# A change to a kernel

A Trainium2 kernel in raw Bass. Each change is traced through the code before it is run; then its result is given, and at the end why.

## The inputs

The reference program's inputs, by name, type and shape:

~~~text
x: float32 [8, 128, 256]
ctx_2048: float32 [8, 128, 256]
g_xattn: float32 [2]
g_ffn: float32 [2]
L0_xattn_ssm_kernel: float32 [16, 256]
L0_xattn_D: float32 [16]
L0_ffn_base_W: float32 [256, 256]
L0_ffn_router_W: float32 [32, 256]
L0_ffn_A: float32 [64, 256]
L0_ffn_B: float32 [256, 64]
L0_ffn_biases: float32 [64]
L1_xattn_wq: float32 [256, 256]
L1_xattn_bq: float32 [256]
L1_xattn_wkv: float32 [512, 256]
L1_xattn_bkv: float32 [512]
L1_xattn_wp: float32 [256, 256]
L1_xattn_bp: float32 [256]
L1_ffn_gate: float32 [8, 256]
L1_ffn_expert_bias: float32 [8]
L1_ffn_w1: float32 [8, 128, 256]
L1_ffn_w2: float32 [8, 256, 128]
L1_ffn_w3: float32 [8, 128, 256]
L1_ffn_shared_w1: float32 [128, 256]
L1_ffn_shared_w2: float32 [256, 128]
L1_ffn_shared_w3: float32 [128, 256]
~~~

## The kernel

This version passes the check below. Parts that the changes do not touch are left out, as marked.

~~~python
from contextlib import ExitStack
import concourse.bass as bass
from concourse import mybir
F32 = mybir.dt.float32
BF16 = mybir.dt.bfloat16
ALU = mybir.AluOpType
ACT = mybir.ActivationFunctionType
AX = mybir.AxisListType
P = 128
VW = 32
NB = 8
DM = 256
NH0, HD0 = 16, 8
NL = DM // P
NH1, HD1 = 16, 16
NR, RP, TOPK = 64, 2, 8
NE, HID = 8, 128
GT = 4
# ... lines 19 to 23 left out
ROUND = 1.5 * 2.0 ** 23
# ... lines 25 to 27 left out
RING = 6
XS = 8
ROWS_AT = {1: (4,), 2: (5,), 3: (6,), 4: (7,), 6: (8,), 7: (9,), 8: (10,), 9: (11, 12), 10: (13,), 11: (14,), 12: (15,)}
D_AT, BIAS_AT = 0, NH0
BV_AT = BIAS_AT + NR
BP_AT = BV_AT + DM
EB_AT = BP_AT + DM
G_AT = EB_AT + NE
ROWS = G_AT + 4
class Steps:
    def __init__(self, eng, sem):
        self.eng, self.sem, self.n = eng, sem, 0
    def mark(self, ins):
        ins.then_inc(self.sem, 1)
        self.n += 1
    def wait(self):
        self.eng.wait_ge(self.sem, self.n)
def build(nc, x, ctxr, kern, consts, rows, cols, wff, bt, wkv, wqp, gate, w1, w3, w2, sw1, sw3, sw2, out):
    with ExitStack() as ctx:
        def sb(name, shape, dt=F32):
            return ctx.enter_context(nc.sbuf_tensor(name, shape, dt))
        def sem(name):
            return ctx.enter_context(nc.semaphore(name))
        PS = ctx.enter_context(nc.psum_tensor("PS", [P, 8, 512], F32))
        X = sb("X", [P, NB, DM])
        CT = sb("CT", [P, NL, NB, P])
        T_R = sb("T_R", [P, NH0 * 2 * P])
# ... lines 55 to 58 left out
        QT = sb("QT", [P, NL, NB, P])
        CON = sb("CON", [P, 2 * P + 2])
        ROW = sb("ROW", [P, ROWS])
        COL = sb("COL", [P, 4])
# ... lines 63 to 65 left out
        WQP = sb("WQP", [P, 4, DM])
        IDB = sb("IDB", [P, P], BF16)
        KP = sb("KP", [NH0, 384])
        lagged = nc.dram_tensor("lagged", [NH0, 384], F32).ap()
        TG = sb("TG", [P, 4])
# ... lines 71 to 75 left out
        EPSC = sb("EPSC", [P, 1])
        HALFM = sb("HALFM", [P, 1])
        WS = sb("WS", [P, 4])
        WR = sb("WR", [P, 4])
        SWPB = sb("SWPB", [P, DM])
        BPG = sb("BPG", [P, DM])
        ONES = sb("ONES", [P, P])
        SM = sb("SM", [P, 512])
        I = CON[:, 0:P]
        T = T_R[:, :].rearrange("p (h c) -> p h c", h=NH0)
        J = CON[:, P:2 * P]
        KV = R1[:, 0:RING * 1024].rearrange("p (s c n) -> p s c n", s=RING, c=NL * NB)
        PR = R2[:, :].rearrange("p (c i h j) -> p c i h j", c=NL * NB, i=8, h=NH0)
        MASK = CON[:, 2 * P:2 * P + 2]
        def carve(region, at=0):
            at = [at]
            def take(n, dt=F32):
                a = at[0]
                words = n if dt is F32 else n // 2
                at[0] += words
# ... lines 96 to 114 left out
        V = t(NB * NH1 * VW).rearrange("p (b h d) -> p b h d", b=NB, h=NH1)
# ... lines 116 to 123 left out
        XPB = t(NB * DM).rearrange("p (b d) -> p b d", b=NB)
        Z0 = XPB
        t = carve(R3)
        WQI = t(4 * DM, BF16).rearrange("p (w k n) -> p w k n", w=2, k=NL)
        WQT = t(4 * DM).rearrange("p (a n) -> p a n", a=4)
        WQB = t(4 * DM, BF16).rearrange("p (a n) -> p a n", a=4)
        DG = t(2 * P).rearrange("p (a n) -> p a n", a=2)
# ... lines 131 to 149 left out
        MX = QT[:, :, :, :].rearrange("p a b n -> p (a b n)").rearrange("p (b d) -> p b d", b=NB)
# ... lines 151 to 158 left out
        AM, AS, AR = SM[:, 0:8], SM[:, 8:16], SM[:, 16:24]
        OM, OS, OR = SM[:, 24:32], SM[:, 32:40], SM[:, 40:48]
        MX1 = SM[:, 48:48 + 32].rearrange("p (a k) -> p a k", a=2)
        RO = SM[:, 80:80 + 32].rearrange("p (a k) -> p a k", a=2)
        take = carve(SM, 112)
        GE, GE1, GS, GM = (take(GT * NE).rearrange("p (b n) -> p b n", b=GT) for _ in range(4))
        GR, GL = (take(GT * NS).rearrange("p (b n) -> p b n", b=GT) for _ in range(2))
        GG = take(NB * NE).rearrange("p (b n) -> p b n", b=NB)
        L = {n: sem("ld_" + n) for n in ("x0", "x1", "kern", "lag", "g", "ctx", "ctx1", "k0", "k1", "k2", "k3", "con", "row", "col", "wff", "bt", "wkv",
                                         "wqp", "gate", "w1", "w3", "w2", "sw1", "sw3", "sw2")}
        ln0 = sem("ln0")
        gates = sem("gates")
        tanh = sem("tanh")
        rstd0 = sem("rstd0")
        z0 = sem("z0")
# ... lines 174 to 179 stand in the diff
        kv_d, kv_p = sem("kv_d"), sem("kv_p")
        conv = sem("conv")
        fold = sem("fold")
# ... lines 183 to 189 stand in the diff
        ktr, kev = sem("ktr"), sem("kev")
        vtr, vev = sem("vtr"), sem("vev")
        isum = sem("isum")
        x1 = sem("x1")
        f_ln, f_rs, f_z = (sem(n) for n in (
            "f_ln",
            "f_rs",
            "f_z"))
        f_tr, f_zt, f_mm = (sem(n) for n in (
            "f_tr",
            "f_zt",
            "f_mm"))
        f_ex, f_rt, f_mt, f_me, f_lo, x2 = (sem(n) for n in (
            "f_ex",
            "f_rt",
# ... lines 205 to 208 left out
        ones_s = sem("ones_s")
        v_ones = sem("v_ones")
        v_b = sem("v_b")
        xpb = sem("xpb")
        v_dg = sem("v_dg")
# ... lines 214 to 248 left out
            "m_z",
            "m_tr",
            "m_zt",
            "m_gl",
            "m_ge",
            "m_gt"))
        e_xb, e_h, e_si, e_ht, e_acc = (sem(n) for n in (
            "e_xb",
            "e_h",
            "e_si",
            "e_ht",
            "e_acc"))
        m_rp = sem("m_rp")
        e_xa, e_xd = sem("e_xa"), sem("e_xd")
# ... lines 263 to 270 stand in the diff
        LATE = 3
        MGT = 2 * GT + 4
        block = ctx.enter_context(nc.Block())
# ... lines 274 to 281 stand in the diff
                                     k[:, :, 0:4].unsqueeze(3).to_broadcast([P, hi - lo, 4, 8]),
                                     k.unsqueeze(2).to_broadcast([P, hi - lo, 4, 8]), ALU.mult)
        def lower(eng, h, lo=0, hi=AB):
            k = CTH[:, lo:hi, HD0 * h + 4:HD0 * h + 8]
            return eng.tensor_tensor(KV[:, h % RING, lo:hi, 32:48].rearrange("p c (i j) -> p c i j", i=4),
                                     k.unsqueeze(3).to_broadcast([P, hi - lo, 4, 4]),
                                     k.unsqueeze(2).to_broadcast([P, hi - lo, 4, 4]), ALU.mult)
        def f_bank(b):
            return 5 if b == NB - 1 else 2 + b % 2
        def v_bank(b):
            return 5 if b < NB - 2 else 4
        def a_bank(b):
            return 4 if b < 2 else 6
        def o_bank(b):
# ... lines 296 to 299 left out
        LOG = 512 - GT * NE
        TC = [0, 2, 4, 10, NH0]
        PLAIN = 2
        UNITS = NG * (NE + 1)
        HALF = DM
# ... lines 305 to 311 left out
        def _(sp):
            def lags(n, src):
                lo, hi = TC[n], TC[n + 1]
                sp.dma_start(T[:, lo:hi, :], bass.AP(src.tensor, lo * 384, [[1, P], [384, hi - lo], [1, 2 * P]])
                             ).then_inc(L["k%d" % n], 16)
            def rows_in(n):
                sp.dma_start(X[:, GT * n:GT * n + GT, :], x[:, GT * n:GT * n + GT, :]).then_inc(L["x%d" % n], 16)
            rows_in(0)
            rows_in(1)
            sp.dma_start(CT[:, 0, :, :], ctxr[:, 0, :, :]).then_inc(L["ctx"], 16)
            lags(0, kern)
            sp.dma_start(CT[:, 1, :, :], ctxr[:, 1, :, :]).then_inc(L["ctx1"], 16)
            sp.wait_ge(L["lag"], 16)
# ... lines 325 to 327 left out
            sp.dma_start(WKV[:, :, :], wkv).then_inc(L["wkv"], 16)
            sp.dma_start(WFF[:, :, :], wff).then_inc(L["wff"], 16)
            sp.dma_start(BT[:, :], bt).then_inc(L["bt"], 16)
            sp.dma_start(WST[:, 0, :].rearrange("p (k e n) -> p k e n", k=NL, e=NE), w1).then_inc(L["w1"], 16)
            sp.dma_start(WST[:, 1, :].rearrange("p (k e n) -> p k e n", k=NL, e=NE), w3).then_inc(L["w3"], 16)
            sp.wait_ge(wcast, 1)
            sp.dma_start(WST[:, 0, :].rearrange("p (e n) -> p e n", e=NE), w2).then_inc(L["w2"], 16)
            for name, dst, src in (("gate", GW, gate), ("sw1", SW1, sw1), ("sw3", SW3, sw3)):
                sp.dma_start(dst, src).then_inc(L[name], 16)
            sp.dma_start(SW2, sw2).then_inc(L["sw2"], 16)
# ... lines 338 to 351 left out
                store(b)
            sp.wait_ge(stored, 16 * NB)
        @block.gpsimd
        def _(pool):
            nc.gpsimd.memset(ONES[:, :], 1.0).then_inc(ones_s, 1)
            nc.gpsimd.memset(HALFM[:, :], -0.5).then_inc(ones_s, 1)
            nc.gpsimd.memset(EPSC[:, :], EPS).then_inc(ones_s, 1)
            nc.gpsimd.memset(GL[:, :, :], FULL).then_inc(ones_s, 1)
            pool.wait_ge(L["kern"], 16)
            nc.gpsimd.tensor_tensor(KP[:, P - 1:P], KP[:, P - 1:P], KP[:, 383:384], ALU.add).then_inc(lag0, 1)
            pool.wait_ge(L["ctx"], 16)
            upper(nc.gpsimd, 1, 0, NB).then_inc(kv_p, 1)
            lower(nc.gpsimd, 1, 0, NB).then_inc(kv_p, 1)
            pool.wait_ge(L["ctx1"], 16)
# ... lines 366 to 381 stand in the diff
                nc.gpsimd.tensor_tensor(v, v, ROW[:, BV_AT:BV_AT + DM].rearrange("p (h d) -> p h d", h=NH1), ALU.add
                                        ).then_inc(v_b, 1)
            def block_keys(b):
                if b == 0:
                    pool.wait_ge(kev, 2)
                if b == GT:
                    pool.wait_ge(kev, 2 * NG)
                if b == 2:
                    pool.wait_ge(a_s0, 2)
                elif b > 2:
                    pool.wait_ge(a_s, b - 2)
                for c in range(2):
                    nc.gpsimd.tensor_tensor(KBD[:, b % 2, c], KT[:, c, b, :].unsqueeze(1).to_broadcast([P, 2, P]),
                                            MASK.unsqueeze(2).to_broadcast([P, 2, P]), ALU.mult).then_inc(kbd, 1)
            def bias_rows(b):
                pool.wait_ge(x2, b + 1)
                nc.gpsimd.tensor_tensor(XPB[:, b, :], X[:, b, :], BPG[:, :], ALU.add).then_inc(xpb, 1)
            def finish(b):
                pool.wait_ge(o_y, b + 1)
                nc.gpsimd.tensor_tensor(Y[:, b % 2, :], Y[:, b % 2, :], SWPB[:, :], ALU.mult).then_inc(o_sc, 1)
                pool.wait_ge(o_sc, b + 1)
                nc.gpsimd.tensor_tensor(X[:, b, :], Y[:, b % 2, :], XPB[:, b, :], ALU.add).then_inc(x3, 1)
            def late_rstd(b):
                pool.wait_ge(m_ln, 2 * (b + 1))
                nc.gpsimd.tensor_scalar(LNV[:, b:b + 1], MV[:, b, 1:2], EPS, None, ALU.add).then_inc(m_rp, 1)
                pool.wait_ge(m_rp, 2 * (b - GT) + 1)
                nc.gpsimd.tensor_tensor(RS[:, b:b + 1], LNV[:, b:b + 1], HALFM[:, 0:1], ALU.pow).then_inc(m_rp, 1)
            def expert_rows(u):
                g, e = divmod(u, NE)
                pool.wait_ge(m_gt, gates_done(g))
                if u == 0:
                    pool.wait_ge(a_et, 4 * NB)
                if u >= XS:
                    pool.wait_ge(e_td[u % XS], 16 * (u // XS))
                for j in range(2):
# ... lines 417 to 432 stand in the diff
            for b in range(NB - 2):
                bias_rows(b)
            bias_values(NB - 2)
            bias_values(NB - 1)
            pool.wait_ge(v_dg, 3)
            for b in range(2, NB):
                block_keys(b)
                if b < 4:
                    bias_rows(b + NB - 4)
                if b >= 5:
                    finish(b - 5)
            for b in range(NB - 5, NB - LATE):
                finish(b)
            late_rstd(GT)
# ... lines 447 to 457 left out
        def _(act):
            act.dma_start(KP[:, :], kern).then_inc(L["kern"], 16)
            act.dma_start(CON[:, :], consts).then_inc(L["con"], 16)
            act.dma_start(ROW[:, :], rows.to_broadcast([P, ROWS])).then_inc(L["row"], 16)
            nc.scalar.preload_act_table_set("natural_log_exp_and_others")
            act.wait_ge(lag0, 1)
            act.dma_start(lagged, KP[:, :]).then_inc(L["lag"], 16)
            act.wait_ge(ones_s, 3)
            def rstd(sem_in, count, lo, hi, done, base):
                act.wait_ge(sem_in, count)
                nc.scalar.activation(LNV[:, lo:hi], MV[:, lo:hi, 1:2].rearrange("p a b -> p (a b)"), ACT.Ln,
                                     bias=EPSC[:, 0:1]).then_inc(done, 1)
                act.wait_ge(done, base + 1)
                nc.scalar.activation(RS[:, lo:hi], LNV[:, lo:hi], ACT.Exp, scale=-0.5).then_inc(done, 1)
            for n in range(2):
                rstd(ln0, NB * (n + 1), GT * n, GT * n + GT, rstd0, 2 * n)
                if n == 1:
                    act.wait_ge(L["row"], 16)
                    nc.scalar.activation(TG[:, :], ROW[:, G_AT:G_AT + 4], ACT.Exp, scale=2.0).then_inc(gates, 1)
                act.wait_ge(nmr, n + 1)
                for b in range(GT * n, GT * n + GT):
                    nc.scalar.activation(Z0[:, b, :], X[:, b, :], ACT.Identity, bias=NMR[:, b:b + 1],
# ... lines 480 to 496 stand in the diff
                nc.scalar.activation(KT[:, c, GT * g:GT * g + GT, :],
                                     PS[:, 4, :].rearrange("p (b m) -> p b m", b=GT),
                                     ACT.Identity, bias=COL[:, 2 + c:3 + c]).then_inc(kev, 1)
            def values_out(b):
                if b == 0:
                    act.wait_ge(v_ones, 2)
                act.wait_ge(vtr, b + 1)
                nc.scalar.copy(V[:, b, :, 0:HD1], PS[:, v_bank(b), 0:DM].rearrange("p (h d) -> p h d", h=NH1)
                               ).then_inc(vev, 1)
            def f_rstd(b):
                rstd(f_ln, 2 * (b + 1), b, b + 1, f_rs, 2 * b)
            def f_evac(b):
                act.wait_ge(f_tr, b + 1)
                nc.scalar.copy(FZT[:, b % 2, :, :],
                               PS[:, f_bank(b), 0:DM].rearrange("p (k n) -> p k n", k=NL)
                               ).then_inc(f_zt, 1)
            def f_exp(b):
                act.wait_ge(f_mm, b + 1)
                nc.scalar.activation(FE[:, b % 2, :], PS[:, 6 + b % 2, 0:32], ACT.Exp, scale=-1.0
                                     ).then_inc(f_ex, 1)
            def f_mev(b):
                act.wait_ge(f_mt, b + 1)
                nc.scalar.activation(FMT[0:NR, b % 2, :], PS[0:NR, f_bank(b), 0:P], ACT.Copy, scale=LORA
# ... lines 520 to 522 left out
            def a_zq_(b):
                act.wait_ge(a_z, AZT * (b + 1))
                nc.scalar.activation(AQ[:, b % 2, :], AT_[:, b % 2, :], ACT.Copy, bias=-ROUND).then_inc(a_zq, 1)
            def a_zt_(b):
                act.wait_ge(a_tr, b + 1)
                nc.scalar.copy(AQT[:, b % 2, :, :],
                               PS[:, a_bank(b), 0:P].bitcast(BF16).rearrange("p (k n) -> p k n", k=NL)
                               ).then_inc(a_zt, 1)
            def a_q0_(b):
                act.wait_ge(a_mm, b + 1)
                nc.scalar.activation(Q0[:, b % 2, :], PS[:, a_bank(b), P:P + DM], ACT.Copy, scale=AS[:, b:b + 1]
                                     ).then_inc(a_q0, 1)
            def a_q_(b):
                act.wait_ge(a_qt, b + 1)
                for c in range(2):
                    nc.scalar.activation(AQH[:, b % 2, c, :], PS[:, a_bank(b), P * c:P * c + P], ACT.Identity,
                                         bias=COL[:, c:c + 1], scale=WS[:, c:c + 1]).then_inc(a_q, 1)
            def a_last_subtract(b):
# ... lines 541 to 543 left out
                for j in range(4):
                    h = 12 + j
                    nc.scalar.activation(SS[:, b % 2, h, :], PS[:, 3, P * j:P * j + P], ACT.Identity,
                                         bias=MX1[:, b % 2, h:h + 1]).then_inc(a_sa, 1)
# ... lines 548 to 552 left out
            def o_pe_(b):
                act.wait_ge(a_pv, b + 1)
                nc.scalar.copy(OTS[:, b % 2, :], PS[:, 7, :]).then_inc(o_pe, 1)
            def o_q_(b):
                act.wait_ge(o_n, ONT * (b + 1))
                nc.scalar.activation(OQ[:, b % 2, :], OT_[:, b % 2, :], ACT.Copy, bias=-ROUND).then_inc(o_q, 1)
            def o_y_(b):
# ... lines 560 to 562 left out
                elif b == NB - 1:
                    act.wait_ge(x3_d, 1)
                nc.scalar.activation(Y[:, b % 2, :], PS[:, o_bank(b), P:P + DM], ACT.Copy, scale=OS[:, b:b + 1]
                                     ).then_inc(o_y, 1)
            def o_ev_(b):
                act.wait_ge(o_tr, b + 1)
                nc.scalar.copy(OQT[:, b % 2, :, :],
# ... lines 570 to 573 left out
            def m_zt_(b):
                act.wait_ge(m_tr, b + 1)
                nc.scalar.copy(MZT[:, b // GT, :, P * (b % GT):P * (b % GT) + P],
                               PS[:, 6, 0:DM].rearrange("p (k n) -> p k n", k=NL)).then_inc(m_zt, 1)
            def m_ge_(g):
# ... lines 579 to 582 left out
                if g == 0:
                    nc.scalar.activation(GE[:, :, :], logits, ACT.Exp, scale=-1.0).then_inc(m_ge, 1)
                else:
                    nc.scalar.activation(GE[:, :, :], logits, ACT.Tanh, scale=0.5).then_inc(m_ge, 1)
# ... lines 587 to 653 left out
            def last_rows(u):
# ... lines 655 to 661 left out
                nc.scalar.activation(XB[:, u % XS, GT - 1, :], MX[:, b, :], ACT.Copy, scale=GG[:, b, e:e + 1]
# ... lines 663 to 692 left out
                silu(v)
                if v == GE_AT:
                    m_ge_(1)
                for u in ROWS_AT.get(v, ()):
                    last_rows(u)
                if v in (1, 2, 3):
                    m_zt_(NB - 4 + v)
            v = UNITS - 1
            act.wait_ge(e_h, 2 * v + 1)
            act.wait_ge(e_ht, v - 1)
            for n in range(2):
                at = slice(HALF * n, HALF * n + HALF)
                nc.scalar.activation(HS[:, v % 2, at], PS[:, 2 + 2 * (v % 2), at], ACT.Silu).then_inc(last_si, 1)
        @block.vector
# ... lines 707 to 729 stand in the diff
                q = QTH[:, :, HD0 * h:HD0 * h + HD0]
                CU = C[:, :, 0:32].rearrange("p c (i j) -> p c i j", i=4)
                q1 = q[:, :, 4:8].unsqueeze(3).to_broadcast([P, AB, 4, 4])
                V_.tensor_tensor(PR[:, :, 0:4, h, :], CU, q[:, :, 0:4].unsqueeze(3).to_broadcast([P, AB, 4, 8]),
                                 ALU.mult).then_inc(prod, 1)
                V_.tensor_tensor(PR[:, :, 4:8, h, 0:4], CU[:, :, :, 4:8].rearrange("p c j i -> p c i j"), q1, ALU.mult
                                 ).then_inc(prod, 1)
                V_.tensor_tensor(PR[:, :, 4:8, h, 4:8], C[:, :, 32:48].rearrange("p c (i j) -> p c i j", i=4), q1,
                                 ALU.mult).then_inc(prod, 1)
            def stats(n):
                dve.wait_ge(L["x%d" % n], 16)
                for b in range(GT * n, GT * n + GT):
                    st.mark(V_.bn_stats(ST6[:, b, :], X[:, b, :]))
                st.wait()
                for b in range(GT * n, GT * n + GT):
                    st.mark(V_.bn_aggr(MV[:, b, :], ST6[:, b, :]))
            def shifts(n):
                dve.wait_ge(rstd0, 2 * n + 2)
                half = slice(GT * n, GT * n + GT)
                V_.scalar_tensor_tensor(NMR[:, half], MV[:, half, 0:1].rearrange("p a b -> p (a b)"), -1.0,
                                        RS[:, half], ALU.mult, ALU.mult).then_inc(nmr, 1)
            stats(0)
            shifts(0)
            stats(1)
            dve.wait_ge(L["ctx"], 16)
            upper(V_, 0, 0, NB).then_inc(kv_d, 1)
            lower(V_, 0, 0, NB).then_inc(kv_d, 1)
            dve.wait_ge(L["con"], 16)
# ... lines 758 to 767 stand in the diff
            s_tg.wait()
            s_tg.mark(V_.reciprocal(TG[:, :], TG[:, :]))
# ... lines 770 to 805 stand in the diff
                V_.tensor_tensor(X[:, b, :], X[:, b, :], PS[:, b % 2, 0:DM], ALU.add).then_inc(x1, 1)
            def f_stats(b, k):
                if k == 0:
                    dve.wait_ge(x1, b + 1)
                    s_ln.mark(V_.bn_stats(ST6[:, b, :], X[:, b, :]))
                else:
                    s_ln.wait()
                    s_ln.mark(V_.bn_aggr(MV[:, b, :], ST6[:, b, :]))
            def f_rows(b):
                dve.wait_ge(f_rs, 2 * (b + 1))
                if b >= 2:
                    dve.wait_ge(f_tr, b - 1)
                V_.tensor_scalar(FZ[:, b % 2, :], X[:, b, :], MV[:, b, 0:1], RS[:, b:b + 1], ALU.subtract, ALU.mult
                                 ).then_inc(f_z, 1)
            def f_route(b, k):
                a, s = b % 2, s_rt
                s.wait()
                if k == 0:
                    dve.wait_ge(f_ex, b + 1)
                    if b == 0:
                        dve.wait_ge(ones_s, 1)
                    s.mark(V_.tensor_tensor(FE1[:, a, :], FE[:, a, :], ONES[:, 0:32], ALU.add))
                elif k == 1:
                    s.mark(V_.reciprocal(FS[:, a, :], FE1[:, a, :]))
                elif k == 2:
                    s.mark(V_.tensor_tensor(FL[:, a, :].rearrange("p (r c) -> p r c", c=RP),
                                            FS[:, a, :].unsqueeze(2).to_broadcast([P, NR // RP, RP]),
                                            ROW[:, BIAS_AT:BIAS_AT + NR].rearrange("p (r c) -> p r c", c=RP), ALU.add))
                elif k == 3:
                    s.mark(V_.max(FM8[:, a, :], FL[:, a, :]))
                elif k == 4:
                    s.mark(V_.match_replace(FR[:, a, :], FM8[:, a, :], FL[:, a, :], GONE))
                elif k == 5:
                    s.mark(V_.scalar_tensor_tensor(FSP[:, a, :], FR[:, a, :], GONE, FL[:, a, :], ALU.is_equal,
                                                   ALU.mult, accum_out=FSUM[:, a:a + 1]))
                elif k == 6:
                    s.mark(V_.reciprocal(FRS[:, a:a + 1], FSUM[:, a:a + 1]))
                else:
                    s.mark(V_.scalar_tensor_tensor(FMG[:, a, :], PS[:, 6 + a, 32:96], FRS[:, a:a + 1],
                                                   FSP[:, a, :], ALU.mult, ALU.mult))
            def f_out(b):
                dve.wait_ge(f_lo, b + 1)
                V_.scalar_tensor_tensor(X[:, b, :], PS[:, 6 + b % 2, 96:352], TG[:, 2:3], X[:, b, :], ALU.mult,
                                        ALU.add).then_inc(x2, 1)
            s_al, s_az, s_on = Steps(dve, a_ln), Steps(dve, a_z), Steps(dve, o_n)
            def a_stats(b, k):
# ... lines 852 to 854 left out
                else:
                    s_al.wait()
                    s_al.mark(V_.bn_aggr(MV[:, b, :], ST6[:, b, :]))
            def a_quant(b, k):
                a, s = b % 2, s_az
                s.wait()
                if k == 0:
                    dve.wait_ge(a_rs, 2 * (b + 1))
                    s.mark(V_.tensor_scalar(AZ[:, a, :], X[:, b, :], MV[:, b, 0:1], RS[:, b:b + 1],
                                            ALU.subtract, ALU.mult))
                elif k == 1:
                    s.mark(V_.tensor_reduce(AM[:, b:b + 1], AZ[:, a, :], AX.X, ALU.max, apply_absolute_value=True))
                elif k == 2:
                    s.mark(V_.tensor_scalar(AS[:, b:b + 1], AM[:, b:b + 1], 1.0 / QMAX, SMIN, ALU.mult, ALU.max))
                elif k == 3:
                    s.mark(V_.reciprocal(AR[:, b:b + 1], AS[:, b:b + 1]))
                else:
                    if b >= 2:
                        dve.wait_ge(a_zq, b - 1)
                    s.mark(V_.tensor_scalar(AT_[:, a, :], AZ[:, a, :], AR[:, b:b + 1], ROUND, ALU.mult, ALU.add))
# ... lines 875 to 882 left out
            def a_subtract(b, c):
                a, ks = b % 2, slice(8 * c, (8, 12)[c])
# ... lines 885 to 888 left out
                V_.tensor_tensor(SS[:, a, ks, :], S4[:, ks, :], MX1[:, a, ks].unsqueeze(2).to_broadcast([P, n, P]),
                                 ALU.add).then_inc(a_sub, 1)
            def o_norm(b, k):
                a, s = b % 2, s_on
                o = PS[:, 7, :].rearrange("p (h d) -> p h d", h=NH1)
                s.wait()
# ... lines 895 to 897 left out
                elif k == 1:
                    s.mark(V_.tensor_tensor(O[:, a, :].rearrange("p (h d) -> p h d", h=NH1), o[:, :, 0:16],
                                            RO[:, a, :].unsqueeze(2).to_broadcast([P, NH1, HD1]), ALU.mult))
                elif k == 2:
                    s.mark(V_.tensor_reduce(OM[:, b:b + 1], O[:, a, :], AX.X, ALU.max, apply_absolute_value=True))
                elif k == 3:
                    s.mark(V_.tensor_scalar(OS[:, b:b + 1], OM[:, b:b + 1], 1.0 / QMAX, SMIN, ALU.mult, ALU.max))
                elif k == 4:
                    s.mark(V_.reciprocal(OR[:, b:b + 1], OS[:, b:b + 1]))
                else:
                    if b >= 2:
                        dve.wait_ge(o_q, b - 1)
                    s.mark(V_.tensor_scalar(OT_[:, a, :], O[:, a, :], OR[:, b:b + 1], ROUND, ALU.mult, ALU.add))
            s_ml, s_mg = Steps(dve, m_ln), Steps(dve, m_gt)
            def m_stats(b, k):
# ... lines 913 to 918 left out
                else:
                    s_ml.wait()
                    s_ml.mark(V_.bn_aggr(MV[:, b, :], ST6[:, b, :]))
            def m_rows(b):
# ... lines 923 to 926 left out
                V_.tensor_scalar(MX[:, b, :], X[:, b, :], MV[:, b, 0:1], RS[:, b:b + 1], ALU.subtract, ALU.mult
                                 ).then_inc(m_z, 1)
            def m_gates(g, k):
                s = s_mg
                s.wait()
                if k == 0 and g == 1:
                    dve.wait_ge(m_ge, g + 1)
                    s.mark(V_.tensor_scalar(GS[:, :, :], GE[:, :, :], 0.5, 0.5, ALU.mult, ALU.add))
                elif k == 1 and g == 1:
                    return
                elif k == 0:
                    dve.wait_ge(m_ge, g + 1)
                    s.mark(V_.tensor_scalar(GE1[:, :, :], GE[:, :, :], 1.0, None, ALU.add))
                elif k == 1:
                    s.mark(V_.reciprocal(GS[:, :, :], GE1[:, :, :]))
                elif k == 2:
                    s.mark(V_.tensor_tensor(GL[:, :, 0:NE], GS[:, :, :],
                                            ROW[:, EB_AT:EB_AT + NE].unsqueeze(1).to_broadcast([P, GT, NE]), ALU.add))
                elif k == 3:
                    for j in range(GT):
                        s.mark(V_.max(GM[:, j, :], GL[:, j, :]))
                elif k == 4:
                    for j in range(GT):
                        s.mark(V_.match_replace(GR[:, j, :], GM[:, j, :], GL[:, j, :], GONE))
                else:
                    s.mark(V_.scalar_tensor_tensor(GG[:, GT * g:GT * g + GT, :], GR[:, :, 0:NE], GONE, GS[:, :, :],
                                                   ALU.is_equal, ALU.mult))
# ... lines 954 to 1040 left out
            def finish(b):
                dve.wait_ge(o_y, b + 1)
                V_.tensor_tensor(Y[:, b % 2, :], Y[:, b % 2, :], SWPB[:, :], ALU.mult).then_inc(y_d, 1)
                dve.wait_ge(xpb, b + 1)
                dve.wait_ge(y_d, b - (NB - LATE) + 1)
                V_.tensor_tensor(X[:, b, :], Y[:, b % 2, :], XPB[:, b, :], ALU.add).then_inc(x3_d, 1)
            def third_rows(u):
# ... lines 1048 to 1054 left out
                V_.tensor_scalar(XB[:, u % XS, 2, :], MX[:, b, :], GG[:, b, e:e + 1], 1.0, ALU.mult, ALU.mult
                                 ).then_inc(e_xd, 1)
            dve.wait_ge(ones_s, 4)
# ... lines 1058 to 1083 left out
            for v in range(UNITS):
                g, e = divmod(v, NE + 1)
                dve.wait_ge(e_h, 2 * v + 2)
                if v == UNITS - 1:
                    dve.wait_ge(e_acc, v - 1)
                    for n in range(2):
                        at = slice(HALF * n, HALF * n + HALF)
                        dve.wait_ge(last_si, n + 1)
                        V_.tensor_tensor(HT[:, v % 2, at], HS[:, v % 2, at], PS[:, 3 + 2 * (v % 2), at], ALU.mult
                                         ).then_inc(last_ht, 1)
                    for j in range(GT):
                        b = GT * g + j
                        dve.wait_ge(last_acc, j // 2 + 1)
                        V_.scalar_tensor_tensor(X[:, b, :], acc(g, j), TG[:, 3:4], X[:, b, :], ALU.mult, ALU.add
# ... lines 1098 to 1103 left out
                V_.tensor_tensor(dst, HS[:, v % 2, :], PS[:, 3 + 2 * (v % 2), :], ALU.mult).then_inc(e_ht, 1)
# ... lines 1105 to 1112 left out
                    for k in range(4):
                        m_gates(1, k)
                if v == GE_AT + 1:
                    for k in range(4, 6):
                        m_gates(1, k)
                for u in ROWS_AT.get(v, ()):
                    third_rows(u)
                if v == NE + 1:
                    g = 0
                    dve.wait_ge(e_acc, NE + 1)
                    for j in range(GT):
                        b = GT * g + j
                        V_.scalar_tensor_tensor(X[:, b, :], acc(g, j),
                                                TG[:, 3:4], X[:, b, :], ALU.mult, ALU.add).then_inc(x4, 1)
        @block.tensor
# ... lines 1128 to 1141 stand in the diff
                elif h in TC:
# ... lines 1143 to 1154 stand in the diff
                at = 2 * (h % 3)
                one, two = (PS[:, k, :].rearrange("p (b c) -> p b c", b=NB)[:, :, 0:48] for k in (at, at + 1))
                M(one, T[:, h, 0:P], kv[:, 0:NB], start=True, stop=True)
                M(two, T[:, h, P:2 * P], kv[:, 0:NB], start=True, stop=False)
# ... lines 1159 to 1164 stand in the diff
            q_transposes(range(GT, NB))
            for h in range(1, NH0):
                convolve(h)
            pe.wait_ge(L["wkv"], 16)
            def keys(u, k):
                g, c = divmod(u, 2)
                if k == 0:
                    if u >= 1:
                        pe.wait_ge(kev, u)
                    else:
                        pe.wait_ge(prod, 3 * NH0)
                ins = M(PS[:, 4, :], WKV[:, k, P * c:P * c + P],
                        CT[:, k, GT * g:GT * g + GT, :], start=(k == 0), stop=(k == NL - 1))
                if k == NL - 1:
                    ins.then_inc(ktr, 1)
            def values(b, k):
                if k == 0 and b >= 1:
                    pe.wait_ge(vev, b)
                if k == 0 and b == NB - 2:
                    pe.wait_ge(a_q, 4)
# ... lines 1185 to 1193 stand in the diff
                        at = ((w * NL + k) * 2 + c) * 64
                        ins = TR(PS[:, 6, at:at + 64].bitcast(BF16), WQB[:, 2 * w + c, P * k:P * k + P], IDB[:, :])
            ins.then_inc(wtr, 1)
            pe.wait_ge(v_dg, 2)
            pe.wait_ge(ones_s, 1)
            for c in range(2):
                ins = M(PS[:, 7, P * c:P * c + P], ONES[:, :], DG[:, c, :], start=True, stop=True)
            ins.then_inc(swp, 1)
            def turn_sums(b):
                if b == 0:
                    pe.wait_ge(prod, 3 * NH0)
                if b >= 2:
# ... lines 1206 to 1212 stand in the diff
                        ins = M(PS[:, b % 2, P * a:P * a + P], PR[:, NB * a + b, i].rearrange("p h j -> p (h j)"), I,
                                start=(i == 0), stop=(i == terms - 1), is_transpose=True)
                ins.then_inc(isum, 1)
            def f_transpose(b):
                pe.wait_ge(f_z, b + 1)
                if b >= 2:
                    pe.wait_ge(f_me, b - 1)
                if b == NB - 1:
                    pe.wait_ge(vev, NB - 2)
                for k in range(NL):
                    ins = TR(PS[:, f_bank(b), P * k:P * k + P], FZ[:, b % 2, P * k:P * k + P], I)
                ins.then_inc(f_tr, 1)
            def f_dense(b):
                pe.wait_ge(f_zt, b + 1)
                if b >= 2:
                    pe.wait_ge(x2, b - 1)
                elif b == 1:
                    pe.wait_ge(v_dg, 3)
                else:
                    pe.wait_ge(wev, 1)
                for k in range(NL):
                    ins = M(PS[:, 6 + b % 2, 0:352], FZT[:, b % 2, k, :], WFF[:, k, :],
                            start=(k == 0), stop=(k == NL - 1))
                ins.then_inc(f_mm, 1)
            def f_mid_t(b):
                pe.wait_ge(f_rt, FRT * (b + 1))
                TR(PS[0:NR, f_bank(b), 0:P], FMG[:, b % 2, :], I).then_inc(f_mt, 1)
            def f_lora(b):
                pe.wait_ge(f_me, b + 1)
                M(PS[:, 6 + b % 2, 96:352], FMT[0:NR, b % 2, :], BT[:, :], start=False, stop=True,
                  skip_group_check=True).then_inc(f_lo, 1)
            pe.wait_ge(L["wff"], 16)
            pe.wait_ge(L["bt"], 16)
            def chain_free(s):
                if s >= 6:
                    pe.wait_ge(m_zt, s - 5)
                elif s >= 4:
                    pe.wait_ge(o_y, s - 3)
                elif s >= 1:
                    pe.wait_ge(a_q, 2 * (s + 2))
                elif s == 0:
                    pe.wait_ge(x2, NB - 1)
                elif s == -1:
# ... lines 1256 to 1258 left out
            def a_transpose(b):
                pe.wait_ge(a_zq, b + 1)
                chain_free(b - 2)
                for k in range(NL):
                    at = 64 * k
                    ins = TR(PS[:, a_bank(b), at:at + 64].bitcast(BF16), AQ[:, b % 2, P * k:P * k + P], IDB[:, :])
                ins.then_inc(a_tr, 1)
            def a_project(b):
                pe.wait_ge(a_zt, b + 1)
                for k in range(NL):
                    ins = M(PS[:, a_bank(b), P:P + DM], AQT[:, b % 2, k, :], WQI[:, 0, k, :], start=(k == 0),
                            stop=(k == NL - 1))
                ins.then_inc(a_mm, 1)
            def a_q_transpose(b):
                pe.wait_ge(a_q0, b + 1)
                for c in range(2):
                    ins = TR(PS[:, a_bank(b), P * c:P * c + P], Q0[:, b % 2, P * c:P * c + P], I)
                ins.then_inc(a_qt, 1)
            def first_scores(half):
# ... lines 1278 to 1282 left out
                for c in range(2):
                    for r in (2 * half, 2 * half + 1):
                        rows = slice(VW * r, VW * r + VW)
                        ins = M(PS[:, r, 2 * P * c:2 * P * c + 2 * P], AQH[rows, 0, c, :],
                                KBD[rows, 0, c].rearrange("p s m -> p (s m)"), start=True, stop=True)
                ins.then_inc(a_s0, 1)
            def a_scores(b):
# ... lines 1290 to 1293 left out
                for c in range(2):
                    for r in range(4):
                        rows = slice(VW * r, VW * r + VW)
                        ins = M(PS[:, r, 2 * P * c:2 * P * c + 2 * P], AQH[rows, b % 2, c, :],
                                KBD[rows, b % 2, c].rearrange("p s m -> p (s m)"), start=True, stop=True)
                ins.then_inc(a_s, 1)
            def a_turn(b, k):
# ... lines 1301 to 1308 left out
                for h in range(4):
                    ins = TR(PS[:, 4 + k % 2, P * h:P * h + P], SS[:, b % 2, 4 * k + h, :], I)
# ... lines 1311 to 1313 left out
            def a_values(b, k):
                if b >= 1 and k == 0:
                    pe.wait_ge(o_n, ONT * (b - 1) + 2)
                elif k == 0:
# ... lines 1318 to 1320 left out
                for n in range(4):
                    ins = M(PS[VW * n:VW * n + VW, 7, P * k:P * k + P], V[:, b, 4 * k + n, :],
# ... lines 1323 to 1325 left out
            def o_rows(b):
                pe.wait_ge(o_pe, b + 1)
                for k in range(4):
                    ins = TR(PS[:, 7, P * k:P * k + P], OTS[:, b % 2, P * k:P * k + P], I)
                ins.then_inc(o_nt, 1)
            def o_transpose(b):
# ... lines 1332 to 1334 left out
                elif b < NB - LATE:
                    chain_free(b + 3)
                elif b < NB - 1:
# ... lines 1338 to 1340 left out
                for k in range(NL):
                    at = 64 * k
                    ins = TR(PS[:, o_bank(b), at:at + 64].bitcast(BF16), OQ[:, b % 2, P * k:P * k + P], IDB[:, :])
                ins.then_inc(o_tr, 1)
            def o_project(b):
                pe.wait_ge(o_ev, b + 1)
                for k in range(NL):
                    ins = M(PS[:, o_bank(b), P:P + DM], OQT[:, b % 2, k, :], WQI[:, 1, k, :], start=(k == 0),
# ... lines 1349 to 1379 left out
            def m_transpose(b):
# ... lines 1381 to 1383 left out
                elif b == GT:
# ... lines 1385 to 1387 left out
                for k in range(NL):
                    ins = TR(PS[:, 6, P * k:P * k + P], MX[:, b, P * k:P * k + P], I)
                ins.then_inc(m_tr, 1)
            def m_logits(g, lo, hi):
                if g == 0:
                    pe.wait_ge(L["gate"], 16)
                pe.wait_ge(m_zt, GT * g + hi)
                for j in range(lo, hi):
                    for k in range(NL):
                        at = LOG + NE * j
                        ins = M(PS[:, 6, at:at + NE], MZT[:, g, k, P * j:P * j + P], GW[:, k, :],
                                start=(k == 0), stop=(k == NL - 1))
                if hi == GT:
# ... lines 1401 to 1440 left out
            def e_hidden(v, n):
# ... lines 1442 to 1446 left out
                elif n == 0 and v == 0:
                    pe.wait_ge(a_sub, 2 * NB)
                    pe.wait_ge(a_sa, 4 * NB)
                elif n == 0:
                    pe.wait_ge(a_ex, 4 * NB)
                w, sw = ((W1, SW1), (W3, SW3))[n]
                for k in range(NL):
                    lhs = w[:, k, e - 1, :] if e >= 1 else sw[:, k, :]
                    rhs = XBT[:, expert(v) % XS, :, k, :] if e >= 1 else MZT[:, g, k, :]
                    ins = M(PS[:, 2 + 2 * (v % 2) + n, :], lhs, rhs, start=(k == 0), stop=(k == NL - 1))
                ins.then_inc(e_h, 1)
            def e_out(v):
# ... lines 1459 to 1463 left out
                elif e == 0:
                    pe.wait_ge(m_ge, NG)
                for j in range(GT):
# ... lines 1467 to 1471 left out
                    ins = M(acc(g, j), src[:, P * j:P * j + P],
# ... lines 1473 to 1479 left out
            for name in ("sw1", "sw3", "sw2"):
                pe.wait_ge(L[name], 16)
# ... lines 1482 to 1513 left out
def kernel(**inputs):
# ... lines 1515 to 1520 left out
    kp = np.zeros((NH0, 384), np.float32)
# ... lines 1522 to 1555 left out
~~~

## The check

Each version is built for the chip and then run in the instruction-level simulator with its race detector on. The run must end, and the outputs must be finite and agree with the reference within bounds. A version can fail by a data race, a semaphore race, a deadlock, NaN or inf, wrong values, a read of memory that it has not written, or a refusal by the build. The simulator fills memory that was never written with NaN and refuses most reads of bytes that still belong to an earlier tile.

## Change 1, to the kernel above

~~~diff
--- before.py
+++ after.py
@@ -174,6 +174,7 @@
         nmr = sem("nmr")
         qtr = sem("qtr")
         qt = sem("qt")
+        qt_a = sem("qt_a")
         lag0 = sem("lag0")
         toep = sem("toep")
         wcast = sem("wcast")
@@ -183,7 +184,8 @@
         prod = sem("prod")
         kbd = sem("kbd")
         prep = sem("prep")
-        wq_b = sem("wq_b")
+        wq_r, wq_b = sem("wq_r"), sem("wq_b")
+        idb, bpg = sem("idb"), sem("bpg")
         wtr = sem("wtr")
         wev = sem("wev")
         swp = sem("swp")
@@ -263,8 +265,10 @@
         e_td = [sem("e_td%d" % n) for n in range(XS)]
         x4, stored = sem("x4"), sem("stored")
         last_si, last_ht, last_acc = sem("last_si"), sem("last_ht"), sem("last_acc")
-        PREP = 15
+        PREP = 9
         FOLD0 = 2
+        FOLD_H = 10
+        WARM = 26
         FRT = 8
         AZT = 5
         ONT = 6
@@ -274,8 +278,8 @@
         AB = NL * NB
         CTH = CT[:, :, :, :].rearrange("p a b n -> p (a b) n")
         QTH = QT[:, :, :, :].rearrange("p a b n -> p (a b) n")
-        def dve_has(h):
-            return h % 4 == 0
+        def q_bank(b):
+            return PS[:, 4 + b // 2, DM * (b % 2):DM * (b % 2) + DM]
         def upper(eng, h, lo=0, hi=AB):
             k = CTH[:, lo:hi, HD0 * h:HD0 * h + HD0]
             return eng.tensor_tensor(KV[:, h % RING, lo:hi, 0:32].rearrange("p c (i j) -> p c i j", i=4),
@@ -366,16 +370,12 @@
             upper(nc.gpsimd, 1, NB, AB).then_inc(kv_p, 1)
             lower(nc.gpsimd, 1, NB, AB).then_inc(kv_p, 1)
             for h in range(2, NH0):
-                if not dve_has(h):
-                    if h >= RING:
-                        pool.wait_ge(conv, h - RING + 1)
-                    if h == 3:
-                        pool.wait_ge(nmr, 2)
-                    upper(nc.gpsimd, h).then_inc(kv_p, 1)
-                    lower(nc.gpsimd, h).then_inc(kv_p, 1)
-            pool.wait_ge(conv, NH0)
-            nc.gpsimd.memset(V[:, :, :, 16:17], 1.0).then_inc(v_ones, 1)
-            nc.gpsimd.memset(V[:, :, :, 17:VW], 0.0).then_inc(v_ones, 1)
+                if h >= RING:
+                    pool.wait_ge(conv, h - RING + 1)
+                if h == 3:
+                    pool.wait_ge(nmr, 2)
+                upper(nc.gpsimd, h).then_inc(kv_p, 1)
+                lower(nc.gpsimd, h).then_inc(kv_p, 1)
             def bias_values(b):
                 pool.wait_ge(vev, b + 1)
                 v = V[:, b, :, 0:HD1]
@@ -417,16 +417,23 @@
                     b = GT * g + j
                     nc.gpsimd.tensor_scalar(XB[:, u % XS, j, :], MX[:, b, :], GG[:, b, e:e + 1], 1.0,
                                             ALU.mult, ALU.mult).then_inc(e_xb, 1)
-            def fold_sums(b):
-                pool.wait_ge(prod, 3 * NH0)
-                pair = PR[:, :, :, :, :].rearrange("p (a b) i h j -> p b a (i h j)", a=NL)[:, b]
-                nc.gpsimd.tensor_tensor(pair[:, :, 0:512], pair[:, :, 0:512], pair[:, :, 512:1024], ALU.add
+            def fold_sums(b, lo, hi):
+                pool.wait_ge(prod, 3 * hi)
+                pair = PR[:, :, :, :, :].rearrange("p (a b) i h j -> p b a i (h j)", a=NL)[:, b]
+                at = slice(HD0 * lo, HD0 * hi)
+                nc.gpsimd.tensor_tensor(pair[:, :, 0:4, at], pair[:, :, 0:4, at], pair[:, :, 4:8, at], ALU.add
                                         ).then_inc(fold, 1)
             for b in range(FOLD0, NB):
-                fold_sums(b)
+                fold_sums(b, 0, FOLD_H)
+            for b in range(FOLD0, NB):
+                fold_sums(b, FOLD_H, NH0)
+                if b == FOLD0 + 1:
+                    pool.wait_ge(conv, NH0)
+                    nc.gpsimd.memset(V[:, :, :, 16:17], 1.0).then_inc(v_ones, 1)
+                    nc.gpsimd.memset(V[:, :, :, 17:VW], 0.0).then_inc(v_ones, 1)
             for b in range(NB - 2):
                 bias_values(b)
-            pool.wait_ge(prep, PREP)
+            pool.wait_ge(bpg, 1)
             pool.wait_ge(isum, NB)
             block_keys(0)
             block_keys(1)
@@ -480,17 +487,33 @@
                                          scale=RS[:, b:b + 1]).then_inc(z0, 1)
             act.dma_start(COL[:, :], cols).then_inc(L["col"], 16)
             act.dma_start(WQP[:, :, :], wqp).then_inc(L["wqp"], 16)
+            act.wait_ge(tanh, 3)
+            for b in range(GT, NB):
+                act.wait_ge(qtr, b + 2 - b % 2)
+                nc.scalar.activation(QT[:, :, b, :], q_bank(b).rearrange("p (a n) -> p a n", a=NL), ACT.Copy,
+                                     scale=TG[:, 0:1]).then_inc(qt_a, 1)
+            act.wait_ge(L["con"], 16)
+            nc.scalar.copy(IDB[:, :], I).then_inc(idb, 1)
+            nc.scalar.activation(BPG[:, :], ROW[:, BP_AT:BP_AT + DM], ACT.Copy, scale=TG[:, 1:2]).then_inc(bpg, 1)
             for n, (name, src, dst) in enumerate((("w1", WST[:, 0, :], W1), ("w3", WST[:, 1, :], W3),
                                                   ("w2", WST[:, 0, :], W2))):
                 act.wait_ge(L[name], 16)
                 shape = (dst.rearrange("p k e n -> p (k e n)") if n < 2 else dst.rearrange("p e n -> p (e n)"))
                 nc.scalar.copy(shape, src).then_inc(wcast, 1)
             for c in range(4):
-                act.wait_ge(prep, 3 + 3 * (c + 1))
+                act.wait_ge(prep, 1 + 2 * (c + 1))
+                nc.scalar.activation(WQT[:, c, :], WQP[:, c, :], ACT.Copy, bias=ROUND, scale=WR[:, c:c + 1]
+                                     ).then_inc(wq_r, 1)
+            for c in range(4):
+                act.wait_ge(wq_r, c + 1)
                 nc.scalar.activation(WQB[:, c, :], WQT[:, c, :], ACT.Copy, bias=-ROUND).then_inc(wq_b, 1)
+            for c in range(2):
+                nc.scalar.activation(DG[:, c, :], I, ACT.Copy, scale=WS[:, 2 + c:3 + c]).then_inc(v_dg, 1)
             act.wait_ge(wtr, 1)
             nc.scalar.copy(WQI[:, :, :, :], PS[:, 6, :].bitcast(BF16).rearrange("p (w k n) -> p w k n", w=2, k=NL)
                            ).then_inc(wev, 1)
+            act.wait_ge(swp, 1)
+            nc.scalar.activation(SWPB[:, :], PS[:, 7, 0:DM], ACT.Copy, scale=TG[:, 1:2]).then_inc(v_dg, 1)
             def keys_out(u):
                 g, c = divmod(u, 2)
                 act.wait_ge(ktr, u + 1)
@@ -707,23 +730,19 @@
         def _(dve):
             V_ = nc.vector
             st = Steps(dve, ln0)
-            def head_products(h):
-                if h >= RING:
-                    dve.wait_ge(conv, h - RING + 1)
-                upper(V_, h).then_inc(kv_d, 1)
-                lower(V_, h).then_inc(kv_d, 1)
             def toeplitz(h):
                 if h in TC:
                     dve.wait_ge(L["k%d" % TC.index(h)], 16)
                 V_.scalar_tensor_tensor(T[:, h, 0:P], J, ROW[:, D_AT + h:D_AT + h + 1], T[:, h, 0:P],
                                         ALU.mult, ALU.add).then_inc(toep, 1)
             def q_out(b):
-                dve.wait_ge(qtr, b + 1)
-                V_.tensor_scalar(QT[:, :, b, :], PS[:, 4 + b % 4, 0:DM].rearrange("p (a n) -> p a n", a=NL),
+                dve.wait_ge(qtr, b + 2 - b % 2)
+                V_.tensor_scalar(QT[:, :, b, :], q_bank(b).rearrange("p (a n) -> p a n", a=NL),
                                  TG[:, 0:1], None, ALU.mult).then_inc(qt, 1)
             def units_of(h):
                 if h == 0:
-                    dve.wait_ge(qt, NB)
+                    dve.wait_ge(qt, GT)
+                    dve.wait_ge(qt_a, GT)
                 dve.wait_ge(conv, h + 1)
                 at = 2 * (h % 3)
                 C = PS[:, at:at + 2, :].rearrange("p a (b c) -> p (a b) c", b=NB)
@@ -758,10 +777,6 @@
             dve.wait_ge(L["row"], 16)
             toeplitz(0)
             shifts(1)
-            dve.wait_ge(L["ctx1"], 16)
-            upper(V_, 0, NB, AB).then_inc(kv_d, 1)
-            lower(V_, 0, NB, AB).then_inc(kv_d, 1)
-            toeplitz(1)
             s_tg = Steps(dve, tanh)
             dve.wait_ge(gates, 1)
             s_tg.mark(V_.tensor_scalar(TG[:, :], TG[:, :], 1.0, None, ALU.add))
@@ -770,36 +785,26 @@
             s_tg.wait()
             s_tg.mark(V_.tensor_scalar(TG[:, :], TG[:, :], -2.0, 1.0, ALU.mult, ALU.add))
             s_tg.wait()
-            for b in range(NB):
+            dve.wait_ge(L["ctx1"], 16)
+            upper(V_, 0, NB, AB).then_inc(kv_d, 1)
+            lower(V_, 0, NB, AB).then_inc(kv_d, 1)
+            toeplitz(1)
+            for b in range(GT):
                 q_out(b)
-            head_products(4)
             pr = Steps(dve, prep)
-            st_dg = Steps(dve, v_dg)
             def scales(c):
                 pr.wait()
                 pr.mark(V_.tensor_scalar(WS[:, c:c + 1], WR[:, c:c + 1], 1.0 / QMAX, SMIN, ALU.mult, ALU.max))
                 pr.wait()
                 pr.mark(V_.reciprocal(WR[:, c:c + 1], WS[:, c:c + 1]))
-                pr.wait()
-                pr.mark(V_.tensor_scalar(WQT[:, c, :], WQP[:, c, :], WR[:, c:c + 1], ROUND, ALU.mult, ALU.add))
             for h in range(NH0):
                 units_of(h)
-                if h % 4 == 2 and h + 6 < NH0:
-                    head_products(h + 6)
-                if h == 5:
-                    pr.mark(V_.tensor_copy(IDB[:, :], I))
-                    pr.mark(V_.tensor_scalar(BPG[:, :], ROW[:, BP_AT:BP_AT + DM], TG[:, 1:2], None, ALU.mult))
                 if h == 7:
                     dve.wait_ge(L["wqp"], 16)
                     pr.mark(V_.tensor_reduce(WR[:, :], WQP[:, :, :], AX.X, ALU.max, apply_absolute_value=True))
                 if 8 <= h < 12:
                     scales(h - 8)
-                if h == 12:
-                    assert pr.n == PREP
-                    for c in range(2):
-                        st_dg.mark(V_.tensor_scalar(DG[:, c, :], I, WS[:, 2 + c:3 + c], None, ALU.mult))
-            dve.wait_ge(swp, 1)
-            st_dg.mark(V_.tensor_scalar(SWPB[:, :], PS[:, 7, 0:DM], TG[:, 1:2], None, ALU.mult))
+            assert pr.n == PREP
             s_ln, s_rt = Steps(dve, f_ln), Steps(dve, f_rt)
             def f_x1(b):
                 dve.wait_ge(isum, b + 1)
@@ -1128,14 +1133,16 @@
         def _(pe):
             M = nc.tensor.matmul
             TR = nc.tensor.transpose
+            def warm():
+                M(PS[:, 3, 0:P], ONES[:, :], ONES[:, :], start=True, stop=True)
             def q_transposes(bs):
                 for b in bs:
                     pe.wait_ge(z0, b + 1)
-                    if b >= 4:
-                        pe.wait_ge(qt, b - 3)
                     for a in range(NL):
-                        ins = TR(PS[:, 4 + b % 4, P * a:P * a + P], Z0[:, b, P * a:P * a + P], I)
+                        ins = TR(q_bank(b)[:, P * a:P * a + P], Z0[:, b, P * a:P * a + P], I)
                     ins.then_inc(qtr, 1)
+                    if b < GT:
+                        warm()
             def convolve(h):
                 if h < PLAIN:
                     pe.wait_ge(toep, h + 1)
@@ -1143,12 +1150,10 @@
                     pe.wait_ge(L["k%d" % TC.index(h)], 16)
                 if h == 0:
                     pe.wait_ge(kv_d, 2)
-                elif dve_has(h):
-                    pe.wait_ge(kv_d, 2 * (h // 4 + 1) + 2)
                 else:
-                    pe.wait_ge(kv_p, 2 * (h - h // 4) + 2)
+                    pe.wait_ge(kv_p, 2 * h + 2)
                 if h == 2:
-                    pe.wait_ge(qt, NB)
+                    pe.wait_ge(qt, GT)
                 if h >= 3:
                     pe.wait_ge(prod, 3 * (h - 2))
                 kv = KV[:, h % RING, :, 0:48]
@@ -1159,6 +1164,9 @@
                 if h == 0:
                     pe.wait_ge(kv_d, 4)
                 M(two, T[:, h, 0:P], kv[:, NB:2 * NB], start=False, stop=True).then_inc(conv, 1)
+            pe.wait_ge(ones_s, 1)
+            for n in range(WARM):
+                warm()
             pe.wait_ge(L["con"], 16)
             q_transposes(range(GT))
             convolve(0)
@@ -1185,9 +1193,9 @@
                 ins = M(PS[:, v_bank(b), 0:DM], CT[:, k, b, :], WKV[:, k, DM:2 * DM], start=(k == 0), stop=(k == NL - 1))
                 if k == NL - 1:
                     ins.then_inc(vtr, 1)
-            pe.wait_ge(prep, 1)
+            pe.wait_ge(idb, 1)
             pe.wait_ge(wq_b, 4)
-            pe.wait_ge(qt, NB)
+            pe.wait_ge(qt_a, GT)
             for w in range(2):
                 for k in range(NL):
                     for c in range(2):
@@ -1206,7 +1214,7 @@
                     pe.wait_ge(x1, b - 1)
                 terms = 8
                 if b >= FOLD0:
-                    pe.wait_ge(fold, b - FOLD0 + 1)
+                    pe.wait_ge(fold, NB - FOLD0 + b - FOLD0 + 1)
                     terms = 4
                 for a in range(NL):
                     for i in range(terms):
~~~

### Trace

1. Diff in order.
 - New semaphores: `qt_a`, `wq_r`, `idb`, `bpg`. `PREP` goes 15 to 9; `FOLD_H`=10 and `WARM`=26 are new.
 - `q_bank(b)` packs two row blocks per bank in banks 4 to 7; `dve_has` goes.
 - Pool builds KV for every head from 2; the V memsets move into the second fold loop.
 - `fold_sums` is split by heads 0..9 and 10..15 (`PR`, `fold`); Pool's `prep` wait becomes `bpg`.
 - ACT gains QT blocks 4..7, IDB, BPG, WQT, DG and SWPB.
 - DVE loses those, loses `head_products`, and does the TG steps before the ctx1 half of head 0.
 - PE gains `warm()` into bank 3, loses its `qt` wait in `q_transposes`, and has new counts in `convolve`, the weight transposes and `turn_sums`.

2. Names and counts. `qt` now ends at 4 (DVE q_out 0..3) and `qt_a` at 4 (ACT 4..7). Every printed old `qt, NB` wait is replaced: in `units_of` by both at GT, in `convolve(2)` by `qt, GT`, before the weight transposes by `qt_a, GT`. Any `qt` wait in left-out lines cannot be checked.

3. Do the packed q banks collide? Blocks 0,1 go to bank 4, 2,3 to 5, 4,5 to 6, 6,7 to 7. A reader of b waits `qtr, b + 2 - b % 2`: b=0 and 1 wait for 2, b=3 for 4, b=4 for 6, b=7 for 8. So both PE writers of a bank are complete before either half is read; the skill says matmuls start and complete in program order. The two readers of one bank are always the same engine. The pairing of waits closes this.

4. Reuse of those banks. `convolve(2)` writes banks 4,5 after `qt` reaches 4, when DVE has read both. Later convolutions rotate over banks 0..5 only. Bank 6 takes the WQB transposes after `qt_a` 4; bank 7 takes the swp matmuls later on the same PE queue, under the same wait. The removed in-loop wait `pe.wait_ge(qt, b - 3)` protected a reuse that no longer exists.

5. `warm()` writes PS bank 3 columns 0..127 from ONES. `pe.wait_ge(ones_s, 1)` comes first, and ONES is the first memset to mark that semaphore. The trips for b=0..3 precede `convolve(0)`; bank 3's first real use is `convolve(1)` (at=2, bank 3), later on PE with `start=True`. No other engine reads the bank until then, so the leftover 128.0 values are overwritten or have their bits cleared.

6. KV counts. Pool marks `kv_p` 4 times for head 1 and twice per head after: after head h, 4+2(h-1)=2h+2. h=1 needs 4, h=8 needs 18, h=15 needs 32; all match. `kv_d` ends at 4, used by head 0 only. For h=6 Pool waits `conv` 1, which frees slot 0; for h=15, conv 10 frees slot 3 (head 9).
 Could head 4's earlier write in slot 4 hit Z0? The carve lines are partly left out. Z0 takes 2048 words and a slot 1024, so any overlap with slot 4 would reach slot 3, slot 5 or the whole of 4 with a neighbour, and Pool already wrote heads 3 and 5 with no wait on the transposes. No fault follows from the printed lines.

7. Startup cycle? DVE: stats, `toeplitz(0)`, `shifts(1)`, then `gates`, which ACT marks before its `nmr, 2` wait. TG takes three marks, so ACT's `tanh, 3` is met. DVE then does the ctx1 half of head 0 (kv_d 4) and toep 2 before waiting on `qtr`. PE does transposes 0..3 (qtr 4), `convolve(0)` with toep 1 and kv_d 4, then transposes 4..7 (qtr 8). ACT drains 4..7, and DVE's `units_of(0)` then gets `qt_a` 4. Nothing in that chain waits on a product. It ends.

8. QT reads: `units_of(0)` waits on both writers before any product. TG[:,0:1] is read by ACT under `tanh, 3`.

9. Prep counts. One reduce plus 4 times 2 makes 9, so the assert holds. WR column c is done at 2c+3, and ACT waits `1 + 2 * (c + 1)` = 3,5,7,9. WQT marks `wq_r`; each WQB conversion waits c+1. ACT Copy takes a pointer scale elsewhere and an immediate bias elsewhere; the skill gives an ACTIVATE both, as immediates or per-partition pointers, in one fused multiply-add. Its single rounding can move a tie by one quantum at most, a negligible change.

10. DG reads WS columns 2,3, finished at prep 9 which ACT has waited for, and `I` under `con`. PE's swp waits `v_dg, 2`, both from ACT. ACT then waits `wtr`, copies WQI, waits `swp`, and writes SWPB as `v_dg` 3. PE needs idb 1, wq_b 4, qt_a 4 for wtr and v_dg 2 for swp: ACT provides all before its own waits. The swp matmuls precede every call of a later PE stage, and the hunk's context shows no `keys` call between; ACT's new `swp` wait ahead of `keys_out` therefore does not close a cycle.

11. SWPB now crosses from ACT to DVE. DVE's `finish` has no `v_dg` wait of its own. It waits `o_y, b + 1`, marked by a much later ACT instruction, and ACT is strict FIFO; moreover `f_dense(1)` waits `v_dg, 3` and DVE's later stages depend on `f_mm`. Bank 7 is guarded by that same `f_dense` wait, and bank 6 by `wev`. Closed.

12. BPG: ACT had waited `row` and `tanh`. Pool waits `bpg, 1` before its first `bias_rows`. The old prep wait also covered DVE's reads of scratch; `isum, NB`, kept beside it, follows wtr and swp on PE and so follows those conversions.

13. Split fold. After indexing b, `pair` is [P,2,8,128]; heads 0..9 are columns 0..79 and 10..15 are 80..127. Operands [P,2,4,80] and [P,2,4,48] have three free dimensions, as the existing products do. The first pass waits prod 30: three marks per head in order, so heads 0..9 are written. DVE's concurrent head 10+ products touch other columns. The second pass waits 48. The sum pairs i with i+4, as the old 0:512 + 512:1024 did.
 `fold` reaches 12. PE for b=2 waits 6+0+1=7, for b=7 waits 12. The seventh mark is b=2's second part, and all six first parts precede it; each Pool core takes its share in order, so completion counts cannot overtake. Four terms then sum correctly.

14. V memsets wait `conv, NH0`, as before, and lie after fold marks 7 and 8. They mark `v_ones` before `values_out(0)` can pass; the remaining folds need nothing from ACT. No cycle appears.

15. Weighing. Every replaced wait was matched by a new count, and no printed line leaves a reader unordered. The riskiest new access is Pool's in-place fold of heads 0..9 while DVE still writes later heads to PR, closed by `pool.wait_ge(prod, 3 * hi)` and disjoint columns; SWPB on DVE is next, closed by `o_y`. Left-out aliases remain the residual risk. The forecast is a pass.

Verdict before the run: it passes the check (chance of passing: 82 in 100).

### Result

The version passed the check. It also gave the right result on a Trainium2 chip.

## Why change 1 passed

A near version failed with a data race:

~~~text
PsumBankConflict: PSUM bank conflict (core 0): DVE READ(PS) and the earlier PE WRITE(PS) both use PSUM bank 4, partitions 0-31, and nothing orders them: the earlier instruction is PE instruction #31 and engine DVE is only synchronized with PE instructions through #28.
Prior Instruction I-1920 :  PE Matmult out=[dt.float32@PS_set+2432:[[4096, 128], [1, 128]]] in=[dt.float32@CON_set:[[258, 128], [1, 128]], dt.float32@R1_set+10896:[[12560, 128], [1, 128]]] start_tensor_calc=True stop_tensor_calc=True is_transpose=True tile_size=(128, 128) tile_position=(0, 0)  update:S[qtr]++1
[cut]
~~~

From that version to this one:

~~~diff
--- before.py
+++ after.py
@@ -490,5 +490,5 @@
             act.wait_ge(tanh, 3)
             for b in range(GT, NB):
-                act.wait_ge(qtr, b + 1)
+                act.wait_ge(qtr, b + 2 - b % 2)
                 nc.scalar.activation(QT[:, :, b, :], q_bank(b).rearrange("p (a n) -> p a n", a=NL), ACT.Copy,
                                      scale=TG[:, 0:1]).then_inc(qt_a, 1)
@@ -737,5 +737,5 @@
                                         ALU.mult, ALU.add).then_inc(toep, 1)
             def q_out(b):
-                dve.wait_ge(qtr, b + 1)
+                dve.wait_ge(qtr, b + 2 - b % 2)
                 V_.tensor_scalar(QT[:, :, b, :], q_bank(b).rearrange("p (a n) -> p a n", a=NL),
                                  TG[:, 0:1], None, ALU.mult).then_inc(qt, 1)
~~~

The easiest place to break is the new packing: `q_bank(b)` puts two row blocks in one PSUM bank, so an engine may read block 0 while PE still writes block 1 in bank 4. The Trainium skill's PSUM page gives the rule: two engines on one bank and quadrant collide even at disjoint columns, so ordering must be by bank.

The line that keeps it right is `dve.wait_ge(qtr, b + 2 - b % 2)`, with its twin on ACT. Blocks 0 and 1 both wait for 2, blocks 2 and 3 for 4, 4 and 5 for 6, 6 and 7 for 8, so both writers of a bank are done before either half is read.

The near version had `b + 1`, so block 0 was read after `qtr` 1. Its message names a PE write at `PS_set+2432`. As 4 × 512 + 256 + 128 = 2432, that is block 1's second transpose in bank 4; the DVE read is likely `q_out(0)`. The message names DVE alone; whether ACT under its own `b + 1` would conflict too, it does not show.

In the earlier kernel `PS[:, 4 + b % 4, 0:DM]` gave blocks 0 to 3 their own banks, and `pe.wait_ge(qt, b - 3)` held the reuse back.

The trace in hindsight. The forecast was right. Step 3 decided it: it computed the paired waits of 2, 4, 6 and 8 and closed the conflict that the near version hit, although step 15 named the fold as the riskiest access. 

Step 6 worked without the left-out carve lines. The message now supplies the place: the operand at `R1_set+10896` is block 1's second half, so Z0 starts at 10896 − 384 = 10512, past KV's 6 × 1024 = 6144 words. Step 2 left possible `qt` waits in left-out lines open; the run ended, so none hung it. Step 9's rounding doubt ended within the bounds, and the result was right on the chip too.

To carry over. When a change packs two producers' outputs into one PSUM bank that another engine reads, check that the reader's wait covers the last writer of the bank, not only the writer of the columns it reads, or that the later writer waits for the reader.
